# A change to a kernel

A Trainium2 kernel in raw Bass. Each change is traced through the code before it is run; then its result is given, and at the end why.

## The inputs

From the reference program:

~~~python
kernel_name = 'mk_adaln_attn_ffn_d1_seqx_r4_40bc87'
~~~

The reference program's inputs, by name, type and shape:

~~~text
x: float32 [64, 64, 1024]
cond_128: float32 [64, 128]
fside_S_0: float32 [64]
L0_cond_W0: float32 [128, 128]
L0_cond_b0: float32 [128]
L0_cond_W1: float32 [128, 128]
L0_cond_b1: float32 [128]
L0_cond_W2: float32 [128, 8]
L0_cond_b2: float32 [8]
L0_cond_weight: float32 [8, 64, 64, 1]
L0_cond_bias_k: float32 [8, 64]
L0_attn_Wq: float32 [1024, 32, 32]
L0_attn_bq: float32 [32, 32]
L0_attn_Wk: float32 [1024, 32, 1]
L0_attn_bk: float32 [32, 1]
L0_attn_Wv: float32 [1024, 32, 1]
L0_attn_bv: float32 [32, 1]
L0_cond2_weight: float32 [64, 16, 9]
L0_cond2_c_weight: float32 [64, 128]
L0_ffn_packed_weight: uint8 [512, 1024]
L0_ffn_scale: float32 []
L0_ffn_zero_point: float32 []
L0_ffn_bias: float32 [1024]
~~~

## The kernel

This version passes the check below. Parts that the changes do not touch are left out, as marked.

~~~python
import concourse.bass as bass
from concourse import mybir
from contextlib import ExitStack
F32 = mybir.dt.float32
F32R = mybir.dt.float32r
I32 = mybir.dt.int32
U8 = mybir.dt.uint8
U16 = mybir.dt.uint16
ALU = mybir.AluOpType
ACT = mybir.ActivationFunctionType
AX = mybir.AxisListType
P = 128
B, S, D = 64, 64, 1024
DH, NH = 32, 32
KE = 8
R = D // P
G, CG = 4, 16
TAPS, PAD = 9, 4
UB = 4
TU = 2
UT = UB * S
TN = UB // TU
NU = B // UB
NT = NU * TU
SLOTS = 16
SLICES = P // KE
W3 = 3 * DH
MW = P + 1
HALF = D // 2
ZLIM = 1000.0
NXT = 2
NXN = 3
NZ = 7
NP = NU + 1
AT = {}
NCOLS = 0
for _name, _n in (("cond", B), ("w0", P), ("w1", P), ("w2", KE), ("b0", 1), ("b1", 1), ("cbias", G), ("scale", 1), ("zero", 1), ("own", 4), ("b2", KE), ("mixb", P), ("brow", W3)):
    AT[_name] = slice(NCOLS, NCOLS + _n)
    NCOLS += _n
def block_program(nc, xt_in, xc_in, cols, mix_w, wq, wvk, conv_w, ctx_w, packed_t, xn_in, bias_in, out):
    ctx = ExitStack()
    with ctx:
        def sb(name, shape, dt=F32):
            return ctx.enter_context(nc.sbuf_tensor(name, shape, dt))
        def ps(name):
            return ctx.enter_context(nc.psum_tensor(name, [P, 512], F32))
        def sem(name):
            return ctx.enter_context(nc.semaphore(name))
# ... lines 49 to 54 left out
        c_lo = sb("c_lo", [P, UB, G, MW], F32R)
        w3 = sb("w3", [P, R, W3])
        z_own = sb("z_own", [P, 3, TU, W3])
        qkv_bias = sb("qkv_bias", [P, TU, W3])
        prob = sb("prob", [P, TU, DH, DH])
        k_sb = sb("k_sb", [P, TU, DH])
        k_max = sb("k_max", [P, TU])
        k_min = sb("k_min", [P, TU])
        top2 = sb("top2", [P, TU, DH])
        den = sb("den", [P, TU, DH])
        rden = sb("rden", [P, TU, DH])
        o_sb = sb("o_sb", [P, 2, TU, DH])
        o_first = sb("o_first", [P, TU, P + 2])
        u_sb = sb("u_sb", [P, 2, UB * P])
        u_hi = sb("u_hi", [P, 2, R, UT], F32R)
        u_lo = sb("u_lo", [P, 2, R, UT], F32R)
        w_ffn = sb("w_ffn", [P, R, D], F32R)
        cw = sb("cw", [P, 2, G, P])
        cw_hi = sb("cw_hi", [P, 2, G, P], F32R)
        cw_lo = sb("cw_lo", [P, 2, G, P], F32R)
        mix_t = sb("mix_t", [P, NT, 2, S])
        packed = sb("packed", [P, R, HALF], U8)
        low4 = sb("low4", [P, R, HALF], U8)
        rest_hi = sb("rest_hi", [P, P], F32R)
        rest_lo = sb("rest_lo", [P, P], F32R)
        ident = sb("ident", [P, P])
        ones = sb("ones", [P, P])
        cols_sb = sb("cols_sb", [P, NCOLS])
        cond_sb, w0_sb, w1_sb, w2_sb, b0_sb, b1_sb, cbias_sb, sc, zero, own, b2_all, mixb_all, brow_all = (
            cols_sb[:, at] for at in AT.values())
        b2_sb = b2_all[0:B, :]
        mixb_sb = mixb_all[0:KE, :]
        brow_sb = brow_all[0:NH, :]
        att = sb("att", [B, 2, KE])
        att_s = sb("att_s", [B, 3])
        mix_bias = sb("mix_bias", [P, NT])
        u_bias = sb("u_bias", [P, G, B])
        cbs = sb("cbs", [P, G])
        zp = sb("zp", [P, 5])
        zi = sb("zi", [P, 1], I32)
        flag = sb("flag", [1, 2], I32)
        bias3 = sb("bias3", [P, W3])
        early = u_sb[:, :, :].rearrange("p i t -> p (i t)")
        ctx_sb = early[:, 0:G * P].rearrange("p (g o) -> p g o", g=G)
        att_r = early[0:B, G * P:G * P + P].rearrange("b (q k) -> b q k", k=KE)
        h_sb = early[:, 5 * P:6 * P].rearrange("p (n b) -> p n b", n=2)
        att_t = early[:, 6 * P:8 * P].rearrange("p (s b) -> p s b", s=4)
        wq_home = [xt[:, 1, :, :].rearrange("p r t -> p (r t)")] + [xn[:, c, :, :].rearrange("p t l -> p (t l)") for c in range(3)]
        sel = o_c[:, :, :, :, :].rearrange("p i n g d -> p (i n g d)").rearrange("p (q r c) -> p q r c", r=R, c=CG)
        z_late = low4[:, :, :].rearrange("p r q -> p (r q)").bitcast(F32)[:, 0:4 * TU * W3].rearrange("p (a t w) -> p a t w", a=4, t=TU)
        wvk_home = prob[:, 1, 0:16, :].rearrange("p (r q) e -> p r (q e)", r=R)
        mixw = prob[:, 0, 0:8, :].rearrange("p d e -> p (d e)").rearrange("p (q i) -> p q i", i=S)
        p_f = [ps("p_f0"), ps("p_f1")]
        p_conv = [ps("p_conv0"), ps("p_conv1")]
        p_ut = [ps("p_ut0"), ps("p_ut1")]
        p_sm = [ps("p_sm0"), ps("p_sm1")]
        p_mixed = p_ut + p_f
        def qkv(a):
            return p_sm[a % 2][:, 0:TU * W3].rearrange("p (t w) -> p t w", t=TU)
        def z_ps(a):
            if a in (2, 3):
                return p_f[1][:, 0:TU * W3]
            if a in (5, 6):
                return p_sm[1][:, TU * W3:2 * TU * W3]
            return p_sm[a % 2 if a < NZ else (Z_AT[a] + 3) % 2][:, TU * W3:2 * TU * W3]
        def z_sb(a):
            return z_own[:, a % NZ, :, :] if a % NZ < 3 else z_late[:, a % NZ - 3, :, :]
        def top(a):
            return p_sm[a % 2][:, TU * W3:TU * W3 + TU * DH].rearrange("p (t d) -> p t d", t=TU)
        def num(a):
            return p_sm[a % 2][:, TU * W3 + TU * DH:TU * W3 + 2 * TU * DH].rearrange("p (t d) -> p t d", t=TU)
        def o_val(k):
            if k < TU:
                return o_first[:, k, 1:P + 1].rearrange("p (d j) -> p d j", j=4)[:, :, 0]
            return o_sb[:, (k // TU) % 2, k % TU, :]
        def copies(p, g):
            return ((p_f[0], p_ut[0], p_ut[1], p_f[0]), (p_f[0], p_sm[0]) * 2)[p][g][:, 0:TN * MW].rearrange("p (n m) -> p n m", n=TN)
        def col3(a):
            return p_sm[a % 2][:, 4 * W3:5 * W3]
        o_dram = nc.dram_tensor("o_dram", [NU, UT, DH], F32).ap()
        s_small = sem("s_small")
        s_mw = sem("s_mw")
        s_wq = [sem(f"s_wq{i}") for i in range(6)]
        s_wvk = sem("s_wvk")
        s_w3vk = sem("s_w3vk")
        s_cw = sem("s_cw")
        s_ctx = sem("s_ctx")
        s_pk = sem("s_pk")
        s_x = [sem(f"s_xt{i}") for i in range(NXT)]
        s_xn = [sem(f"s_xn{i}") for i in range(NXN)]
        s_bias = sem("s_bias")
        s_xc = [sem(f"s_xcl{i}") for i in range(2)]
        s_out = [sem(f"s_out{i}") for i in range(NXN)]
        s_ow = sem("s_ow")
        s_oc = [sem(f"s_oc{i}") for i in range(2)]
        s_ident = sem("s_ident")
        s_ones = sem("s_ones")
        s_oz = sem("s_oz")
        s_sel = sem("s_sel")
        s_rep = sem("s_rep")
        s_cwh = sem("s_cwh")
        s_cwl = sem("s_cwl")
        s_pe0 = sem("s_pe0")
        s_act0 = sem("s_act0")
        s_att = sem("s_att")
        s_mixb = sem("s_mixb")
        s_b3 = sem("s_b3")
        s_mixed = sem("s_mixed")
        s_mixt = sem("s_mixt")
        s_mixz = sem("s_mixz")
        s_w3 = sem("s_w3")
        s_col = sem("s_col")
        s_colc = sem("s_colc")
        s_zp = sem("s_zp")
        s_cbs = sem("s_cbs")
        s_flag = sem("s_flag")
        s_rest = sem("s_rest")
        s_nib = sem("s_nib")
        s_wf = sem("s_wf")
        s_wfp = sem("s_wfp")
        s_cb = sem("s_cb")
        s_ub = sem("s_ub")
        s_z = sem("s_z")
        s_zc = sem("s_zc")
        s_mix = sem("s_mix")
        s_qb = sem("s_qb")
        s_qkv = sem("s_qkv")
        s_top = sem("s_top")
        s_score = sem("s_score")
        s_sub = sem("s_sub")
        s_exp = sem("s_exp")
        s_den = sem("s_den")
        s_pv = sem("s_pv")
        s_num = sem("s_num")
        s_rden = sem("s_rden")
        s_o = sem("s_o")
        s_xo = sem("s_xo")
        s_xb = sem("s_xb")
        s_add = sem("s_add")
        s_edge = sem("s_edge")
        s_ch = sem("s_ch")
        s_cl = sem("s_cl")
        s_cl1 = sem("s_cl1")
        s_conv = sem("s_conv")
        s_u = sem("s_u")
        s_ut = sem("s_ut")
        s_uh = sem("s_uh")
        s_ul = sem("s_ul")
        s_f = sem("s_f")
        s_res = sem("s_res")
        block = ctx.enter_context(nc.Block())
        Z_AT = {7: 1, 8: 2, 9: 3, 10: 4, 11: 6, 12: 7, 13: 9, 14: 10, 15: 11}
        def unit_at(d):
            return [v for v in Z_AT if Z_AT[v] == d][0]
        def z_before(a):
            return max([a + 1] + [NZ] * (a >= 3) + [v + 1 for v in Z_AT if Z_AT[v] <= a - 3])
        def unit_of(p):
            return max(p - 1, 0)
        def batches(p):
            return range(TN * p, TN * p + TN) if p < TU else range(UB)
        def added(p, g):
            return G * p + g + 1 if p <= TU else 3 * G + 3 * (G * (p - 3) + g + 1)
        def lowered(p, g):
            return G * p + g + 1 if p < TU else G * p + g - 1
        def rows_of(v, p, g):
            n = batches(p)
            return v[:, n[0]:n[-1] + 1, g, :]
        def columns(v, p):
            return v[:, 0:len(batches(p)) * P]
        def ut_view(v, p, g):
            n = batches(p)
            return v[:, unit_of(p) % 2, :, n[0] * S:n[-1] * S + S].rearrange("p r (n g c) -> p g n r c", n=len(n), g=G)[:, g, :, :, :]
        def weights(nibble, half):
            return w_ffn[:, :, 512 * half:512 * half + 512].rearrange("p r (q e) -> p r q e", e=2)[:, :, :, nibble]
        @block.sync
        def _(eng):
            def load_x(u):
                if u >= NXT:
                    eng.wait_ge(s_z, u - NXT + 1)
                eng.dma_start(xt[:, u % NXT, :, :], xt_in[u]).then_inc(s_x[u % NXT], 16)
            def load_n(u):
                if u >= NXN:
                    eng.wait_ge(s_out[u % NXN], 32 * (u // NXN))
                eng.dma_start(xn[:, u % NXN, :, :], xn_in[u].rearrange("t p l -> p t l")).then_inc(s_xn[u % NXN], 16)
            def load_c(u):
                if u >= 2:
                    eng.wait_ge(s_cl, lowered(u - 1, G - 1))
                eng.dma_start(xc[:, u % 2, :, :, :], xc_in[u]).then_inc(s_xc[u % 2], 16)
            def store(k):
                u, t = k // TU, k % TU
                eng.wait_ge(s_res, 2 * k + 2)
                eng.dma_start(out[u, t], xn[:, u % NXN, t, :]).then_inc(s_out[u % NXN], 16)
            def save_o(a, t):
                eng.wait_ge(s_o, TU * a + t + 1)
                eng.dma_start(o_dram[a, t * P:(t + 1) * P, :], o_sb[:, a % 2, t, :]).then_inc(s_ow, 16)
            def spread_o(a):
                eng.wait_ge(s_ow, 32 * a)
                eng.wait_ge(s_add, added(max(a - 1, 1), G - 1))
                for r in range(R if a > 1 else R // 2):
                    eng.dma_start(o_c[r * CG:(r + 1) * CG, a % 2, :, :, :].rearrange("c n g d -> c (n g) d"),
                                  o_dram[a].rearrange("(k c) d -> c k d", c=CG)).then_inc(s_oc[a % 2], 16)
            def load_bias():
                eng.dma_start(bias_n[:, :], bias_in).then_inc(s_bias, 16)
            def load_packed():
                eng.dma_start(packed[:, :, :], packed_t).then_inc(s_pk, 16)
            def load_conv_weights():
                eng.dma_start(cw[:, :, :, :], conv_w).then_inc(s_cw, 16)
            def load_context():
                eng.dma_start(ctx_sb[:, :, :], ctx_w).then_inc(s_ctx, 16)
            def load_wq(n, r, c, at):
                eng.dma_start(wq_home[c][:, at:at + len(r) * D], wq[:, r[0]:r[-1] + 1, :]).then_inc(s_wq[n], 16)
            eng.dma_start(cols_sb[:, :], cols).then_inc(s_small, 16)
# ... lines 267 to 318 left out
            for i in range(5, NU + 2):
                d = i - 2
                if i < NU:
                    save_o(i, 0)
                    save_o(i, 1)
                if i - 3 in Z_AT.values() and unit_at(i - 3) + 2 < NU:
                    load_x(unit_at(i - 3) + 2)
                if i < NU:
# ... lines 327 to 338 left out
            for n in range(NXN):
                eng.wait_ge(s_out[n], 32 * len(range(n, NU, NXN)) + (16 if n == (NU - 1) % NXN else 0))
        @block.gpsimd
        def _(eng):
# ... lines 343 to 349 left out
            def add_o(p, g):
# ... lines 351 to 354 left out
                if g == 0:
                    eng.wait_ge(s_xc[b % 2], 16 * (b // 2 + 1))
                    eng.wait_ge(s_oc[b % 2], 16 * R * ((b + 1) // 2))
                else:
                    eng.wait_ge(s_add, added(p, g - 1))
                eng.tensor_tensor(x4[:, :, :, 0:3], x4[:, :, :, 0:3], o.unsqueeze(3).broadcast_to([P, UB, DH, 3]), ALU.add).then_inc(s_add, 1)
                if p == TU:
                    return
                eng.tensor_tensor(x4[0:64, :, :, 3], x4[0:64, :, :, 3], o[0:64], ALU.add).then_inc(s_add, 1)
                eng.wait_ge(s_add, added(p, g) - 2)
                eng.tensor_tensor(x0[64:P, :, :, 0], x0[64:P, :, :, 0], o[64:P], ALU.add).then_inc(s_add, 1)
            def c_low(p, g):
                if p >= TU:
                    eng.wait_ge(s_add, added(p, min(g + 1, G - 1)))
                eng.wait_ge(s_ch, G * p + g + 1)
                if p >= TU:
                    eng.wait_ge(s_conv, G * (p - 1) + g + 1)
                eng.tensor_tensor(rows_of(c_lo, p, g), rows_of(xc[:, unit_of(p) % 2, :, :, :], p, g),
                                  rows_of(c_hi, p, g).bitcast(F32), ALU.subtract).then_inc(s_cl, 1)
            def x_bias(k):
                u = k // TU
                if k % TU == 0 and u:
                    eng.wait_ge(s_add, added(u + 1, G - 1))
                eng.wait_ge(s_xn[u % NXN], 16 * (u // NXN + 1))
                if k == 0:
                    eng.wait_ge(s_bias, 16)
                x = xn[:, u % NXN, k % TU, :]
                eng.tensor_tensor(x, x, bias_n[:, :], ALU.add).then_inc(s_xb, 1)
            def x_o(k):
                u, t = k // TU, k % TU
                eng.wait_ge(s_xb, k + 1)
                eng.wait_ge(s_o, k + 1)
                runs = xn[:, u % NXN, t, :].rearrange("p (d e) -> p d e", d=DH)
                eng.tensor_tensor(runs, runs, o_val(k).unsqueeze(2).broadcast_to([P, DH, D // DH]), ALU.add).then_inc(s_xo, 1)
            def quarter_of_weights():
                eng.wait_ge(s_nib, 1)
                eng.wait_ge(s_zp, 5)
                eng.tensor_scalar(weights(0, 1), low4[:, :, 256:512], zp[:, 4:5], None, ALU.add).then_inc(s_wfp, 1)
            def split_conv_weights():
                eng.wait_ge(s_cw, 16)
                eng.tensor_copy(cw_hi[:, :, :, :], cw[:, :, :, :]).then_inc(s_cwh, 1)
                eng.wait_ge(s_cwh, 1)
                eng.tensor_tensor(cw_lo[:, :, :, :], cw[:, :, :, :], cw_hi[:, :, :, :].bitcast(F32), ALU.subtract).then_inc(s_cwl, 1)
# ... lines 398 to 459 left out
        def _(eng):
            eng.dma_start(mixw, mix_w).then_inc(s_mw, 16)
            for n, bias in enumerate((b0_sb, b1_sb)):
                eng.wait_ge(s_pe0, n + 1)
                eng.activation(h_sb[:, n, :], p_sm[0][:, 64 * n:64 * n + 64], ACT.Gelu, bias=bias).then_inc(s_act0, 1)
            eng.wait_ge(s_att, 2)
            eng.activation(att[:, 1, :], att[:, 0, :], ACT.Exp, scale=-1.0, bias=att_s[:, 0:1], accum_out=att_s[:, 1:2]).then_inc(s_act0, 1)
            eng.wait_ge(s_wvk, 16)
            eng.activation(w3[:, :, DH:W3], wvk_home, ACT.Copy).then_inc(s_w3vk, 1)
            for j in range(4):
                eng.wait_ge(s_mixed, j + 1)
# ... lines 471 to 476 left out
            def convert_weights(half, part):
                eng.wait_ge(s_nib, half + 1)
                eng.wait_ge(s_zp, 5)
                eng.activation(weights(half, part), (low4, packed)[half][:, :, 256 * part:256 * part + 256], ACT.Identity, bias=zp[:, 4:5]).then_inc(s_wf, 1)
            def z_copy(a):
                eng.wait_ge(s_z, a + 1)
                if a >= NZ:
                    eng.wait_ge(s_mix, a - NZ + 1)
                if a == 0:
                    for t in range(TU):
                        ins = eng.activation(z_sb(0)[:, t, :], p_conv[t][:, 0:W3], ACT.Copy)
                    ins.then_inc(s_zc, 1)
                else:
                    eng.activation(z_sb(a).rearrange("p t w -> p (t w)"), z_ps(a), ACT.Copy).then_inc(s_zc, 1)
            def exp(a, t):
                eng.wait_ge(s_sub, TU * a + t + 1)
                flat = prob[:, t, :, :].rearrange("p d e -> p (d e)")
                eng.activation(flat, flat, ACT.Exp, scale=float(DH) ** -0.5).then_inc(s_exp, 1)
            def c_high(p, g):
                eng.wait_ge(s_add, added(p, g))
                if p == TU and g == 0:
                    eng.wait_ge(s_edge, 2)
                if p >= TU:
                    eng.wait_ge(s_conv, G * (p - 1) + g + 1)
                eng.activation(rows_of(c_hi, p, g), rows_of(xc[:, unit_of(p) % 2, :, :, :], p, g), ACT.Copy).then_inc(s_ch, 1)
            def u_copy(p, g):
                eng.wait_ge(s_conv, G * p + g + 1)
                if G * p + g >= 2:
                    eng.wait_ge(s_ut, G * p + g - 1)
                else:
                    eng.wait_ge(s_ub, G)
                for i, n in enumerate(batches(p)):
                    bat = UB * unit_of(p) + n
                    ins = eng.activation(u_sb[:, g % 2, i * P:(i + 1) * P], p_conv[g % 2][:, i * P:(i + 1) * P], ACT.Identity,
                                         bias=u_bias[:, g, bat:bat + 1], scale=sc)
                ins.then_inc(s_u, 1)
            def u_high(p, g):
                eng.wait_ge(s_ut, G * p + g + 1)
                b = unit_of(p)
                if b >= 2:
                    eng.wait_ge(s_f, 4 * (b - 1))
                eng.activation(ut_view(u_hi, p, g), columns(p_ut[g % 2], p).rearrange("p (n r c) -> p n r c", n=len(batches(p)), r=R), ACT.Copy).then_inc(s_uh, 1)
            def bias_of_u():
                eng.wait_ge(s_cb, 1)
                eng.wait_ge(s_cbs, 1)
                for g in range(G):
                    eng.activation(u_bias[:, g, :], p_ut[0][:, B * g:B * g + B], ACT.Identity, bias=cbs[:, g:g + 1], scale=sc).then_inc(s_ub, 1)
            def load_x6():
                eng.wait_ge(s_z, 5)
                eng.dma_start(xt[:, 0, :, :], xt_in[6]).then_inc(s_x[0], 16)
            def spread_half():
                eng.wait_ge(s_ow, 32)
                eng.wait_ge(s_add, TU * G)
                for r in range(R // 2, R):
                    eng.dma_start(o_c[r * CG:(r + 1) * CG, 1, :, :, :].rearrange("c n g d -> c (n g) d"),
                                  o_dram[1].rearrange("(k c) d -> c k d", c=CG)).then_inc(s_oc[1], 16)
            eng.wait_ge(s_ident, 2)
            eng.activation(sel[:, :, :, :], ident[:, :].rearrange("p (q c) -> p q c", c=CG).unsqueeze(2).broadcast_to([P, TN * G, R, CG]), ACT.Copy).then_inc(s_sel, 1)
            z_copy(0)
            convert_weights(0, 0)
            exp(0, 0)
            exp(0, 1)
            bias_of_u()
            z_copy(1)
            convert_weights(1, 0)
            c_high(0, 0)
            convert_weights(1, 1)
            c_high(0, 1)
            c_high(0, 2)
            u_copy(0, 0)
            u_high(0, 0)
            u_copy(0, 1)
            c_high(0, 3)
            z_copy(2)
            u_high(0, 1)
            c_high(1, 0)
            exp(1, 0)
            u_copy(0, 2)
            exp(1, 1)
            u_copy(0, 3)
            u_high(0, 2)
            c_high(1, 1)
            z_copy(3)
            c_high(1, 2)
            u_copy(1, 0)
            u_high(0, 3)
            z_copy(4)
            c_high(1, 3)
            u_copy(1, 1)
            spread_half()
            load_x6()
            u_high(1, 0)
            u_copy(1, 2)
            exp(2, 0)
            c_high(2, 0)
            z_copy(5)
            c_high(2, 1)
            u_high(1, 1)
            exp(2, 1)
            c_high(2, 2)
            u_copy(1, 3)
            u_copy(2, 0)
            c_high(2, 3)
            u_high(1, 2)
            z_copy(6)
            u_high(1, 3)
            u_copy(2, 1)
            u_copy(2, 2)
            u_high(2, 0)
            u_high(2, 1)
            u_copy(2, 3)
            u_high(2, 2)
            u_high(2, 3)
            z_copy(7)
            exp(3, 0)
            c_high(3, 0)
            exp(3, 1)
            c_high(3, 1)
            c_high(3, 2)
            u_copy(3, 0)
            u_copy(3, 1)
            u_copy(3, 2)
            c_high(3, 3)
            u_high(3, 0)
            u_high(3, 1)
            u_copy(3, 3)
            u_high(3, 2)
            u_high(3, 3)
            c_high(4, 0)
            exp(4, 0)
            z_copy(8)
            c_high(4, 1)
            c_high(4, 2)
            exp(4, 1)
            u_copy(4, 0)
            c_high(4, 3)
            u_copy(4, 1)
            u_high(4, 0)
            u_copy(4, 2)
            u_high(4, 1)
            u_copy(4, 3)
            u_high(4, 2)
            exp(5, 0)
            u_high(4, 3)
            for p in range(5, NP):
                a = unit_of(p) + 1
                c_high(p, 0)
                if a < NU:
                    exp(a, 1)
                c_high(p, 1)
                c_high(p, 2)
                if p - 2 in Z_AT.values():
                    z_copy(unit_at(p - 2))
                c_high(p, 3)
                u_copy(p, 0)
                u_copy(p, 1)
                u_high(p, 0)
                u_high(p, 1)
                u_copy(p, 2)
                u_copy(p, 3)
                u_high(p, 2)
# ... lines 638 to 641 left out
        def _(eng):
            eng.wait_ge(s_small, 16)
            eng.wait_ge(s_pe0, 3)
            eng.scalar_tensor_tensor(out=att[:, 0, :], in0=p_sm[0][0:B, 128:128 + KE], scalar=-1.0, in1=b2_sb, op0=ALU.mult, op1=ALU.subtract).then_inc(s_att, 1)
            eng.wait_ge(s_att, 1)
            eng.tensor_reduce(att_s[:, 0:1], att[:, 0, :], AX.X, ALU.min).then_inc(s_att, 1)
# ... lines 648 to 651 left out
            eng.wait_ge(s_pe0, 4)
            eng.tensor_tensor(att_t[:, :, :], p_sm[0][:, 192:192 + B].unsqueeze(1).broadcast_to([P, 4, B]),
                              own.unsqueeze(2).broadcast_to([P, 4, B]), ALU.mult).then_inc(s_att, 1)
            def sum_heads(n, r, c, at):
                eng.wait_ge(s_wq[n], 16)
                eng.tensor_reduce(w3[:, r[0]:r[-1] + 1, 0:DH],
                                  wq_home[c][:, at:at + len(r) * D].rearrange("p (t d h) -> p t d h", t=len(r), h=NH),
                                  AX.X, ALU.add).then_inc(s_w3, len(r))
            sum_heads(0, (0, 1), 0, 0)
            eng.wait_ge(s_pe0, 5)
            eng.tensor_copy(bias3[:, :], p_sm[1][:, 0:W3]).then_inc(s_b3, 1)
            eng.wait_ge(s_pe0, 6)
            for h in range(2):
                eng.tensor_copy(mix_bias[h * S:h * S + S, :], p_sm[0][h * S:h * S + S, 256 + h:256 + B:2]).then_inc(s_mixb, 1)
            sum_heads(1, (2, 3), 1, 0)
            eng.tensor_scalar(zp[:, 1:2], zero, ZLIM, -ZLIM, ALU.min, ALU.max).then_inc(s_zp, 1)
            eng.tensor_scalar(cbs[:, :], cbias_sb, sc, None, ALU.mult).then_inc(s_cbs, 1)
            eng.wait_ge(s_zp, 1)
# ... lines 670 to 685 left out
            def down(v):
                return v.unsqueeze(2).broadcast_to([P, DH, DH])
            def along(v):
                return v.unsqueeze(1).broadcast_to([P, DH, DH])
            def bias_of_qkv(a):
                if a == 0:
                    eng.wait_ge(s_col, 1)
                for t in range(TU):
                    eng.scalar_tensor_tensor(out=qkv_bias[:, t, :], in0=col3(a if a else 1), scalar=mix_bias[:, TU * a + t:TU * a + t + 1],
                                             in1=bias3[:, :], op0=ALU.mult, op1=ALU.add).then_inc(s_qb, 1)
                if a == 0:
                    eng.tensor_copy(col3(0), col3(1)).then_inc(s_colc, 1)
            def softmax_top(a):
# ... lines 699 to 701 left out
                eng.wait_ge(s_qb, TU * (a + 1))
                eng.tensor_tensor(k_sb[:, :, :], qkv(a)[:, :, 2 * DH:W3], qkv_bias[:, :, 2 * DH:W3], ALU.add).then_inc(s_qkv, 1)
                eng.tensor_tensor(qkv(a)[:, :, 0:2 * DH], qkv(a)[:, :, 0:2 * DH], qkv_bias[:, :, 0:2 * DH], ALU.add).then_inc(s_qkv, 1)
                q, k = qkv(a)[:, :, 0:DH], k_sb[:, :, :]
                eng.wait_ge(s_qkv, 2 * a + 1)
                for dst, op in ((k_max, ALU.max), (k_min, ALU.min)):
                    eng.tensor_reduce(dst[:, :], k, AX.X, op).then_inc(s_top, 1)
                eng.wait_ge(s_qkv, 2 * a + 2)
# ... lines 710 to 712 left out
                eng.wait_ge(s_top, 5 * a + 4)
                eng.tensor_tensor(top(a), top(a), top2[:, :, :], ALU.max).then_inc(s_top, 1)
            def score(a, t):
                eng.tensor_tensor(prob[:, t, :, :], down(qkv(a)[:, t, 0:DH]), along(k_sb[:, t, :]), ALU.mult).then_inc(s_score, 1)
            def subtract(a, t):
                eng.wait_ge(s_score, TU * a + t + 1)
                eng.wait_ge(s_top, 5 * a + 5)
                eng.tensor_tensor(prob[:, t, :, :], prob[:, t, :, :], down(top(a)[:, t, :]), ALU.subtract).then_inc(s_sub, 1)
            def sum_exp(a, t):
                eng.wait_ge(s_exp, TU * a + t + 1)
                eng.tensor_reduce(den[:, t, :], prob[:, t, :, :], AX.X, ALU.add).then_inc(s_den, 1)
            def times_v(a, t):
                eng.wait_ge(s_den, TU * a + t + 1)
                eng.tensor_tensor(prob[:, t, :, :], prob[:, t, :, :], along(qkv(a)[:, t, DH:2 * DH]), ALU.mult).then_inc(s_pv, 1)
            def sum_v(a, t):
                eng.wait_ge(s_pv, TU * a + t + 1)
                eng.tensor_reduce(num(a)[:, t, :], prob[:, t, :, :], AX.X, ALU.add).then_inc(s_num, 1)
            def divide(a, t):
# ... lines 731 to 734 left out
                if a == 0:
                    eng.wait_ge(s_oz, 1)
                    eng.tensor_tensor(o_first[:, t, 1:P + 1].rearrange("p (d j) -> p d j", j=4), num(0)[:, t, :].unsqueeze(2).broadcast_to([P, DH, 4]),
                                      rden[:, t, :].unsqueeze(2).broadcast_to([P, DH, 4]), ALU.mult).then_inc(s_o, 1)
                    return
                if a >= 3:
                    eng.wait_ge(s_xo, TU * (a - 1))
                    eng.wait_ge(s_ow, 32 * (a - 2))
                eng.tensor_tensor(o_val(k), num(a)[:, t, :], rden[:, t, :], ALU.mult).then_inc(s_o, 1)
            def add_first(p, g):
                if p == 0 and g == 0:
                    eng.wait_ge(s_xc[0], 16)
                eng.wait_ge(s_rep, G * p + g + 1)
                x = rows_of(xc[:, 0, :, :, :], p, g)
                eng.tensor_tensor(x, copies(p, g), x, ALU.add).then_inc(s_add, 1)
            def add_edges():
                eng.wait_ge(s_xc[1], 16)
                eng.wait_ge(s_oc[1], 16 * R)
                for rows, at in ((slice(0, 64), 1), (slice(64, P), 0)):
                    x = xc[rows, 1, :, :, at:at + P].rearrange("p n g (d j) -> p n g d j", j=4)[:, :, :, :, 3 * at]
                    eng.tensor_tensor(x, x, o_c[rows, 1, :, :, :], ALU.add).then_inc(s_edge, 1)
            def c_low(p, g):
                eng.wait_ge(s_ch, G * p + g + 1)
                eng.wait_ge(s_conv, G * (p - 1) + g + 1)
                eng.tensor_tensor(rows_of(c_lo, p, g), rows_of(xc[:, unit_of(p) % 2, :, :, :], p, g),
                                  rows_of(c_hi, p, g).bitcast(F32), ALU.subtract).then_inc(s_cl1, 1)
            def turn_u(p, g):
                eng.wait_ge(s_u, G * p + g + 1)
                if G * p + g >= 2:
                    eng.wait_ge(s_ul, G * p + g - 1)
                else:
                    eng.wait_ge(s_add, g + 2)
                eng.transpose(columns(p_ut[g % 2], p), columns(u_sb[:, g % 2, :], p)).then_inc(s_ut, 1)
            def u_low(p, g):
                eng.wait_ge(s_uh, G * p + g + 1)
                eng.tensor_tensor(ut_view(u_lo, p, g), columns(p_ut[g % 2], p).rearrange("p (n r c) -> p n r c", n=len(batches(p)), r=R),
                                  ut_view(u_hi, p, g).bitcast(F32), ALU.subtract).then_inc(s_ul, 1)
            def finish(k, half):
                eng.wait_ge(s_f, 2 * k + half + 1)
                if half == 0:
                    eng.wait_ge(s_xo, k + 1)
                    eng.wait_ge(s_xb, k + 1)
                x = xn[:, (k // TU) % NXN, k % TU, 512 * half:512 * half + 512]
                eng.tensor_tensor(x, p_f[half][:, :], x, ALU.add).then_inc(s_res, 1)
            def attend(a, t):
                sum_exp(a, t)
                times_v(a, t)
                sum_v(a, t)
                divide(a, t)
            def scores(a):
                softmax_top(a)
                for t in range(TU):
                    score(a, t)
                    subtract(a, t)
            pairs, low = packed[:, :, :].bitcast(U16), low4[:, :, :].bitcast(U16)
            def low_nibbles():
                eng.wait_ge(s_pk, 16)
                eng.tensor_scalar(low, pairs, 0x0F0F, None, ALU.bitwise_and).then_inc(s_nib, 1)
            def high_nibbles():
                eng.wait_ge(s_nib, 1)
                eng.tensor_scalar(pairs, pairs, 4, 0x0F0F, ALU.logical_shift_right, ALU.bitwise_and).then_inc(s_nib, 1)
# ... lines 796 to 922 left out
            subtract(5, 0)
            turn_u(4, 2)
            finish(5, 0)
            turn_u(4, 3)
            u_low(4, 2)
            u_low(4, 3)
            for i in range(5, NU + 2):
                a, b, d = i, i - 1, i - 2
                if a < NU:
                    score(a, 1)
                    subtract(a, 1)
                finish(TU * d - 1, 1)
                if a < NU:
                    sum_exp(a, 0)
                    sum_exp(a, 1)
                    times_v(a, 0)
                    times_v(a, 1)
                    sum_v(a, 0)
                finish(TU * d, 0)
                if a < NU:
                    divide(a, 0)
                    sum_v(a, 1)
                    divide(a, 1)
                if a + 1 < NU:
                    softmax_top(a + 1)
                if b < NU:
                    turn_u(b + 1, 0)
                    turn_u(b + 1, 1)
                finish(TU * d, 1)
                if b < NU:
                    u_low(b + 1, 0)
                    u_low(b + 1, 1)
                if a + 1 < NU:
                    score(a + 1, 0)
                if b < NU:
                    turn_u(b + 1, 2)
                if a + 1 < NU:
                    subtract(a + 1, 0)
                if b < NU:
                    turn_u(b + 1, 3)
                    u_low(b + 1, 2)
                finish(TU * d + 1, 0)
                if b < NU:
                    u_low(b + 1, 3)
            finish(NT - 1, 1)
        @block.tensor
        def _(eng):
            mm = eng.matmul
            def keep_busy(bank, n):
                for _ in range(n):
                    mm(bank[:, 0:P], ones[:, :], ones[:, :], start=True, stop=True)
            def project(a, t, half=None):
                if t == 0 and not half:
                    eng.wait_ge(s_x[a % NXT], 16 * (a // NXT + 1))
                    if a == 1:
                        eng.wait_ge(s_colc, 1)
                    if a in (3, 6):
                        eng.wait_ge(s_zc, a)
                    if a == 4:
                        eng.wait_ge(s_add, TU * G)
                    if a in (4, 5):
                        eng.wait_ge(s_o, TU * (a - 3))
                    if a >= NZ:
                        eng.wait_ge(s_o, TU * (Z_AT[a] + 2))
                for r in range(R) if half is None else range(4 * half, 4 * half + 4):
                    last = mm(z_ps(a)[:, t * W3:(t + 1) * W3], xt[:, a % NXT, r, t * P:(t + 1) * P], w3[:, r, :], start=(r == 0), stop=(r == R - 1))
                if t == TU - 1 and half != 0:
                    last.then_inc(s_z, 1)
            def mix(a):
                eng.wait_ge(s_zc, a + 1 if a < 2 else 5 if a == 2 else z_before(a))
                if a >= 2:
                    eng.wait_ge(s_o, TU * (a - 1))
                for t in range(TU):
                    last = mm(qkv(a)[:, t, :], mix_t[:, TU * a + t, :, :].rearrange("p h s -> p (h s)"), z_sb(a)[:, t, :], start=True, stop=True)
                last.then_inc(s_mix, 1)
            def conv(p, g):
                if p == 0 and g == 0:
                    eng.wait_ge(s_cwl, 1)
                if G * p + g >= 2:
                    eng.wait_ge(s_u, G * p + g - 1)
                if p == TU and g < 2:
                    eng.wait_ge(s_cl1, g + 1)
                else:
                    eng.wait_ge(s_cl, lowered(p, g))
                n = 0
                for shift in range(2):
                    for w, src in ((cw_hi, c_hi), (cw_hi, c_lo), (cw_lo, c_hi)):
                        last = mm(columns(p_conv[g % 2], p), w[:, shift, g, :], rows_of(src, p, g)[:, :, shift:shift + P], start=(n == 0), stop=(n == 5))
                        n += 1
                last.then_inc(s_conv, 1)
            def product(k, half, r, u, **flags):
                t = k % TU
                return mm(p_f[half][:, :], u[:, (k // TU) % 2, r, t * P:(t + 1) * P], w_ffn[:, r, 512 * half:512 * half + 512], **flags)
            def open_bank(k, half):
                if k:
                    eng.wait_ge(s_res, 2 * k + half - 1)
                elif half == 0:
                    eng.wait_ge(s_add, TU * G - 1)
                else:
                    eng.wait_ge(s_zc, 4)
                product(k, half, 0, u_hi, start=True, stop=False)
            def linear(k, slot):
                half, n = slot // 4, slot % 4
                if slot == 0:
                    if k == 0:
                        eng.wait_ge(s_wf, 2)
                        eng.wait_ge(s_rest, 2)
                    eng.wait_ge(s_ul, G * (k + 1 if k < TU else k // TU + 2))
                    open_bank(k, 0)
                for r in (2 * n, 2 * n + 1):
                    if r:
                        product(k, half, r, u_hi, start=False, stop=False)
                    if r < R - 1:
                        product(k, half, r, u_lo, start=False, stop=False)
                    else:
                        if half == 0:
                            if k == 0:
                                eng.wait_ge(s_wf, 3)
                                eng.wait_ge(s_wfp, 1)
                            open_bank(k, 1)
                            with eng.If(inexact != 0):
                                for q in range(R):
                                    for u in (u_hi, u_lo):
                                        for w in (rest_hi, rest_lo):
                                            for h in range(2):
                                                mm(p_f[h][:, :], u[:, (k // TU) % 2, q, (k % TU) * P:(k % TU) * P + P],
                                                   w[:, :].unsqueeze(1).broadcast_to([P, 4, P]), start=False, stop=False)
                        product(k, half, r, u_lo, start=False, stop=True).then_inc(s_f, 1)
            def context():
                eng.wait_ge(s_ctx, 16)
                for g in range(G):
                    last = mm(p_ut[0][:, B * g:B * g + B], ctx_sb[:, g, :], cond_sb, start=True, stop=True)
                last.then_inc(s_cb, 1)
            def copy_o(p, g):
                if g == 0:
                    eng.wait_ge(s_o, p + 1)
                    if p == 0:
                        eng.wait_ge(s_sel, 1)
                        eng.wait_ge(s_ub, G)
                if p or g == 3:
                    eng.wait_ge(s_add, 1 if p == 0 else max(G, G + g - 1))
                for n in range(TN):
                    for h in range(2):
                        last = mm(copies(p, g)[h * S:h * S + S, n, :], sel[:, n * G + g, 4 * h:4 * h + 4, :].rearrange("p r c -> p (r c)"),
                                  o_first[:, p, h:h + MW], start=True, stop=True)
                last.then_inc(s_rep, 1)
            eng.wait_ge(s_small, 16)
            mm(p_sm[0][:, 0:B], w0_sb, cond_sb, start=True, stop=True).then_inc(s_pe0, 1)
            eng.wait_ge(s_act0, 1)
            mm(p_sm[0][:, B:2 * B], w1_sb, h_sb[:, 0, :], start=True, stop=True).then_inc(s_pe0, 1)
            eng.wait_ge(s_act0, 2)
            mm(p_sm[0][0:B, 128:128 + KE], h_sb[:, 1, :], w2_sb, start=True, stop=True).then_inc(s_pe0, 1)
            eng.wait_ge(s_att, 4)
            eng.wait_ge(s_ident, 2)
            eng.transpose(p_sm[0][:, 192:192 + B], att_r[:, :, :].rearrange("b q k -> b (q k)"), ident[0:B, 0:B]).then_inc(s_pe0, 1)
            eng.wait_ge(s_ones, 1)
            mm(p_sm[1][:, 0:W3], ones[0:NH, :], brow_sb, start=True, stop=True).then_inc(s_pe0, 1)
            eng.wait_ge(s_att, 5)
            eng.wait_ge(s_mw, 16)
            for n in range(4):
                for j in range(4):
                    rows = slice(32 * j, 32 * j + 32)
                    for h in range(2):
                        last = mm(p_mixed[j][h * S:h * S + S, P * n:P * n + P].rearrange("p (s t) -> p s t", s=4), mixw[rows, n, :], att_t[rows, :, h::2],
                                  start=True, stop=True)
                    if n == 3:
                        last.then_inc(s_mixed, 1)
            mm(p_sm[0][:, 256:256 + B], mixb_sb, att_t[0:KE, 0, :], start=True, stop=True).then_inc(s_pe0, 1)
            keep_busy(p_conv[0], 7)
            eng.wait_ge(s_x[0], 16)
            eng.wait_ge(s_w3vk, 1)
            eng.wait_ge(s_b3, 1)
            eng.wait_ge(s_mixb, 2)
            for r in range(R):
                eng.wait_ge(s_w3, r + 1)
                last = mm(col3(1), ones[:, :], w3[:, r, :], start=(r == 0), stop=(r == R - 1))
                if r == R - 1:
                    last.then_inc(s_col, 1)
                for t in range(TU):
                    last = mm(p_conv[t][:, 0:W3], xt[:, 0, r, t * P:(t + 1) * P], w3[:, r, :], start=(r == 0), stop=(r == R - 1))
            last.then_inc(s_z, 1)
            eng.wait_ge(s_colc, 1)
            eng.wait_ge(s_mixt, 8)
            mix(0)
            project(2, 0, 0)
            project(1, 0, 0)
            project(2, 0, 1)
            project(1, 0, 1)
            context()
            project(2, 1, 0)
            project(1, 1, 0)
            project(1, 1, 1)
            eng.wait_ge(s_flag, 1)
            inexact = eng.value_load(flag[0:1, 0:1], min_val=0, max_val=1)
            copy_o(0, 0)
            mix(1)
            copy_o(0, 1)
            project(2, 1, 1)
            copy_o(0, 2)
            conv(0, 0)
            copy_o(0, 3)
            conv(0, 1)
            copy_o(1, 0)
            copy_o(1, 1)
            conv(0, 2)
            conv(0, 3)
            project(3, 0, 0)
            copy_o(1, 2)
            project(3, 0, 1)
            conv(1, 0)
            copy_o(1, 3)
            project(3, 1, 0)
            project(4, 0, 0)
            project(3, 1, 1)
            conv(1, 1)
            project(4, 0, 1)
            project(4, 1, 0)
            project(4, 1, 1)
            conv(1, 2)
            mix(2)
            project(5, 0, 0)
            project(5, 0, 1)
            project(5, 1, 0)
            linear(0, 0)
            linear(0, 1)
            project(5, 1, 1)
            linear(0, 2)
            linear(0, 3)
            linear(0, 4)
            linear(0, 5)
            project(6, 0, 0)
            project(6, 0, 1)
            conv(1, 3)
            conv(2, 0)
            project(6, 1, 0)
            linear(0, 6)
            project(6, 1, 1)
            linear(0, 7)
            conv(2, 1)
            conv(2, 2)
            linear(1, 0)
            mix(3)
            conv(2, 3)
            linear(1, 1)
            linear(1, 2)
            project(7, 0)
            linear(1, 3)
            linear(1, 4)
            linear(1, 5)
            linear(1, 6)
            project(7, 1)
            linear(1, 7)
            mix(4)
            linear(2, 0)
            linear(2, 1)
            linear(2, 2)
            conv(3, 0)
            linear(2, 3)
            linear(2, 4)
            linear(2, 5)
            linear(2, 6)
            linear(2, 7)
            conv(3, 1)
            conv(3, 2)
            project(8, 0)
            project(8, 1)
            linear(3, 0)
            conv(3, 3)
            linear(3, 1)
            linear(3, 2)
            linear(3, 3)
            linear(3, 4)
            linear(3, 5)
            linear(3, 6)
            linear(3, 7)
            conv(4, 0)
            linear(4, 0)
            linear(4, 1)
            linear(4, 2)
            linear(4, 3)
            linear(4, 4)
            linear(4, 5)
            conv(4, 1)
            linear(4, 6)
            mix(5)
            linear(4, 7)
            conv(4, 2)
            linear(5, 0)
            linear(5, 1)
            conv(4, 3)
            linear(5, 2)
            linear(5, 3)
            linear(5, 4)
# ... lines 1216 to 1218 left out
            for d in range(3, NU):
                if d in Z_AT.values():
                    project(unit_at(d), 0)
                    project(unit_at(d), 1)
# ... lines 1223 to 1247 left out
def kernel(**inputs):
# ... lines 1249 to 1251 left out
    def arr(name):
        return np.asarray(inputs[name])
# ... lines 1254 to 1265 left out
    mixb[0:KE] = np.tile(arr("L0_cond_bias_k"), (1, 2))
    brow = np.zeros((P, W3), np.float32)
    brow[0:NH, 0:DH] = arr("L0_attn_bq").T
    brow[0, DH:2 * DH] = arr("L0_attn_bv").reshape(DH)
# ... lines 1270 to 1272 left out
    def rows(v):
        return np.broadcast_to(v.reshape(1, -1), (P, v.size))
    small = {"cond": arr("cond_128").T, "w0": arr("L0_cond_W0"), "w1": arr("L0_cond_W1"), "w2": arr("L0_cond_W2"),
             "b0": arr("L0_cond_b0").reshape(P, 1), "b1": arr("L0_cond_b1").reshape(P, 1),
             "cbias": np.tile(arr("fside_S_0").reshape(G, CG).T, (R, 1)),
# ... lines 1278 to 1294 left out
    for name, a in arrays.items():
        arrays[name] = a = np.ascontiguousarray(a)
        args[name] = nc.dram_tensor(name + "_in", a.shape, mybir.dt.from_np(a.dtype), kind="ExternalInput").ap()
    args["out"] = nc.dram_tensor("out_0", (NU, TU, P, D), F32, kind="ExternalOutput").ap()
# ... lines 1299 to 1302 left out
~~~

## The check

Each version is built for the chip and then run in the instruction-level simulator with its race detector on. The run must end, and the outputs must be finite and agree with the reference within bounds. A version can fail by a data race, a semaphore race, a deadlock, NaN or inf, wrong values, a read of memory that it has not written, or a refusal by the build. The simulator fills memory that was never written with NaN and refuses most reads of bytes that still belong to an earlier tile. The race detector takes semaphore waits and drains, with what follows from them, as order. Queue order serves between TensorE's matmuls and transposes, except in the row-tile case below; on another engine it does not order a compute instruction's write after an earlier compute instruction's read, whatever the distance. It also counts as data races, when nothing orders them, two engines on one PSUM bank and 32-partition quadrant, reads included; two matmuls from different row tiles of one tiling mode into one bank and quadrant; and two Pool instructions in which different Q7 cores both read or both write the same 16 partitions, the cores being counted from each operand's start partition. A wait on an engine's compute instruction covers its earlier compute instructions. Most reads of SBUF or PSUM bytes last written under another tensor's name are refused, padding included.

## Change 1, to the kernel above

~~~diff
--- before.py
+++ after.py
@@ -112,11 +112,9 @@
         def qkv(a):
             return p_sm[a % 2][:, 0:TU * W3].rearrange("p (t w) -> p t w", t=TU)
         def z_ps(a):
-            if a in (2, 3):
+            if 2 <= a < NZ:
                 return p_f[1][:, 0:TU * W3]
-            if a in (5, 6):
-                return p_sm[1][:, TU * W3:2 * TU * W3]
-            return p_sm[a % 2 if a < NZ else (Z_AT[a] + 3) % 2][:, TU * W3:2 * TU * W3]
+            return p_sm[1 if a < NZ else (Z_AT[a] + 3) % 2][:, TU * W3:2 * TU * W3]
         def z_sb(a):
             return z_own[:, a % NZ, :, :] if a % NZ < 3 else z_late[:, a % NZ - 3, :, :]
         def top(a):
@@ -207,7 +205,7 @@
         def unit_at(d):
             return [v for v in Z_AT if Z_AT[v] == d][0]
         def z_before(a):
-            return max([a + 1] + [NZ] * (a >= 3) + [v + 1 for v in Z_AT if Z_AT[v] <= a - 3])
+            return max([a + 1] + [v + 1 for v in Z_AT if Z_AT[v] <= a - 3])
         def unit_of(p):
             return max(p - 1, 0)
         def batches(p):
@@ -561,15 +559,16 @@
             u_copy(1, 0)
             u_high(0, 3)
             z_copy(4)
+            load_x6()
+            z_copy(5)
+            z_copy(6)
             c_high(1, 3)
             u_copy(1, 1)
             spread_half()
-            load_x6()
             u_high(1, 0)
             u_copy(1, 2)
             exp(2, 0)
             c_high(2, 0)
-            z_copy(5)
             c_high(2, 1)
             u_high(1, 1)
             exp(2, 1)
@@ -578,7 +577,6 @@
             u_copy(2, 0)
             c_high(2, 3)
             u_high(1, 2)
-            z_copy(6)
             u_high(1, 3)
             u_copy(2, 1)
             u_copy(2, 2)
@@ -976,12 +974,8 @@
                     eng.wait_ge(s_x[a % NXT], 16 * (a // NXT + 1))
                     if a == 1:
                         eng.wait_ge(s_colc, 1)
-                    if a in (3, 6):
+                    if 3 <= a < NZ:
                         eng.wait_ge(s_zc, a)
-                    if a == 4:
-                        eng.wait_ge(s_add, TU * G)
-                    if a in (4, 5):
-                        eng.wait_ge(s_o, TU * (a - 3))
                     if a >= NZ:
                         eng.wait_ge(s_o, TU * (Z_AT[a] + 2))
                 for r in range(R) if half is None else range(4 * half, 4 * half + 4):
@@ -989,7 +983,7 @@
                 if t == TU - 1 and half != 0:
                     last.then_inc(s_z, 1)
             def mix(a):
-                eng.wait_ge(s_zc, a + 1 if a < 2 else 5 if a == 2 else z_before(a))
+                eng.wait_ge(s_zc, z_before(a))
                 if a >= 2:
                     eng.wait_ge(s_o, TU * (a - 1))
                 for t in range(TU):
@@ -1019,7 +1013,7 @@
                 elif half == 0:
                     eng.wait_ge(s_add, TU * G - 1)
                 else:
-                    eng.wait_ge(s_zc, 4)
+                    eng.wait_ge(s_zc, NZ)
                 product(k, half, 0, u_hi, start=True, stop=False)
             def linear(k, slot):
                 half, n = slot // 4, slot % 4
@@ -1132,8 +1126,8 @@
             conv(1, 0)
             copy_o(1, 3)
             project(3, 1, 0)
+            project(3, 1, 1)
             project(4, 0, 0)
-            project(3, 1, 1)
             conv(1, 1)
             project(4, 0, 1)
             project(4, 1, 0)
@@ -1143,20 +1137,20 @@
             project(5, 0, 0)
             project(5, 0, 1)
             project(5, 1, 0)
+            project(5, 1, 1)
+            project(6, 0, 0)
+            project(6, 0, 1)
+            project(6, 1, 0)
+            project(6, 1, 1)
             linear(0, 0)
             linear(0, 1)
-            project(5, 1, 1)
             linear(0, 2)
             linear(0, 3)
             linear(0, 4)
             linear(0, 5)
-            project(6, 0, 0)
-            project(6, 0, 1)
             conv(1, 3)
             conv(2, 0)
-            project(6, 1, 0)
             linear(0, 6)
-            project(6, 1, 1)
             linear(0, 7)
             conv(2, 1)
             conv(2, 2)
~~~

### Trace

1. The diff, hunk by hunk.
- `z_ps`: z of units 2..6 all go to `p_f[1]` columns 0:192. Before, 4 used `p_sm[0]` and 5, 6 used `p_sm[1]`. Unit 1 stays in `p_sm[1]`; units 7 and up are unchanged.
- `z_before`: the `[NZ] * (a >= 3)` term goes.
- ACT queue: `load_x6`, `z_copy(5)` and `z_copy(6)` move to just after `z_copy(4)`, ahead of `c_high(1, 3)` and `spread_half`.
- `project`: units 3..6 wait `s_zc >= a`. The `s_add` 8 wait of unit 4 and the `s_o` waits of 4 and 5 go.
- `mix`: waits `z_before(a)` for all a.
- `open_bank(0, 1)`: `s_zc` 4 becomes 7.
- PE queue: `project(3,1,1)` moves ahead of `project(4,0,0)`; all of projects 5 and 6 come before `linear(0, 0)`.

2. `p_f[1]` as a single slot. `z_copy(a)` waits `s_z >= a+1` and adds 1 to `s_zc`, in order 0..6. Project 3 waits `s_zc` 3, so `z_copy(2)` has read the bank. Project 4 waits 4, after project 3 is complete in the new PE order. Project 5 waits 5 and project 6 waits 6. Does any project start a unit while the previous one is partly accumulated? The order 3,1,1 before 4,0,0 and 5,1,1 before 6,0,0 says no.

3. Accumulation bits in `p_f[1]`. `start=(r == 0)` clears the bits of the whole bank on its quadrants, as the Trainium skill's PSUM page says. Within a unit, t=0 runs r=0..7 before t=1 begins, and the convs and `mix(2)` in between write other banks. Unit 2 is interleaved only with project 1 in `p_sm[1]`, `context` in `p_ut[0]` and copies in `p_f[0]`/`p_ut`. No open group loses its bits.

4. `p_f[1]` handed over to the FFN. `open_bank(0, 1)` runs inside `linear(0, 3)` at r=7 and now waits `s_zc` 7, so `z_copy(6)` is done. Project 6 is already issued ahead of it. Later uses wait `s_res` as before. `copies` never names `p_f[1]`; its early use as `p_mixed[3]` lies before `s_mixt` 8, waited ahead of `mix(0)`.

5. Does the new ACT position deadlock? ACT sits at `z_copy(5)` until project 5 ends. Ahead of project 5 on PE:
- `conv(1,1)`: `s_u` 4 and `s_cl` 6. `u_copy(0,0..3)` and `c_high(1,1)` precede `z_copy(3)`.
- `conv(1,2)`: `s_u` 5 and `s_cl` 7. `u_copy(1,0)` and `c_high(1,2)` precede `z_copy(4)`.
- `mix(2)`: `z_before(2)` = 3, and `s_o` 2.
- project 5: `s_zc` 5 and `s_x[1]` 48.
Project 6 needs `s_zc` 6 and `s_x[0]` 64; `load_x6` is issued before `z_copy(5)` and waits `s_z` 5, which `z_copy(4)` already waited for. None of these needs `c_high(1,3)`, `u_copy(1,1)` or `spread_half`. No cycle on these printed lines.

6. The load of x5. `load_x(5)` waits `s_z >= 4`, but its place in the sync queue is left out. A cycle would need it behind something fed by `c_high(1,3)`, such as `load_c(2)` (`s_cl` 8). `s_z` 4 comes well before that, and nothing printed shows such an order.

7. After `z_copy(6)`: `spread_half` waits `s_ow` 32 and `s_add` 8, neither fed by later ACT work. PE passes `linear(0,0)`..`(0,5)`, whose last new wait is `s_zc` 7, then `conv(1,3)` waits `s_u` 6 from `u_copy(1,1)`, reached after `z_copy(6)`. `u_copy(1,1)` needs `s_conv` 6 from `conv(1,1)`, already done. The chain closes.

8. xt slot 0 under unit 6: `s_z` 5 means project 4 has completed, so its reads of the slot are over. Slot 1 is governed by `load_x(5)` with `s_z` 4. Both hold.

9. z storage. `z_copy(3..6)` write 768 bytes each in `z_late`, 3072 bytes of `low4`. Could the earlier copies 5 and 6 overtake `quarter_of_weights`, which reads `low4[:, :, 256:512]`? That same instruction reads bytes 256..511, which `z_copy(3)` overwrites in its unchanged place, so the ordering needed for `z_copy(3)` already covers 5 and 6. ACT's own `convert_weights(0, 0)` is ordered before by the chain through `s_ub`, DVE and PE ahead of `z_copy(3)`. Names agree, since `z_late` is a view of `low4`.

10. `mix` after the weaker waits. `mix(3)` waits 4, with z3 present, and writes `p_sm[1]`; copies 5 and 6 no longer read that bank, and `s_o` 4 covers DVE's unit 1. `z_before(4)` = 8 because `Z_AT[7]` = 1, so `z_copy(7)`, which reads `p_sm[0]`, precedes `mix(4)`. `z_before(5)` = 9. `mix(0)` and `mix(1)` keep 1 and 2. The removed `s_o` waits of projects 4 and 5 guarded `p_sm` banks those projects no longer touch.

11. The removed `s_add` 8 wait. `copies(1, 3)` is `p_sm[0]`, read by `add_first(1, 3)` on DVE; `mix(2)` writes `p_sm[0]` next. Formerly project 4 waited `s_add` 8 ahead of `mix(2)`. What still orders them? `conv(1,2)` reaches `s_add` 7 through `s_cl` 7, `s_ch` 7 and `c_high(1,2)`: one short. It also reaches `s_ut` 3 through `s_u` 5 and `u_copy(1,0)`, and project 4's `s_zc` 4 passes `u_high(0,2)`, again `s_ut` 3. So the pair is ordered if `add_first(1,3)` stands before `turn_u(0,2)` on the DVE queue, and is a bank race otherwise. The DVE order there is left out.

12. Feasibility of that order: `add_first(1,3)` needs `copy_o(1,3)`, behind `conv(1,0)`, which needs `s_u` 3 and `s_cl` 5; neither needs `turn_u(0,2)`. So the safe order is possible without a cycle, and so is the unsafe one. Printed lines do not decide it.

13. Operands: `p_f[1][:, 0:192]` has the same shape as the old slices, and ACT may read PSUM. No tensor is added.

14. Weighing. Slot reuse, waits, queue order and hand-over form one consistent scheme. The riskiest access is `mix(2)` writing `p_sm[0]` after `copy_o(1, 3)`; the printed closing lines reach `s_add` 7 and `s_ut` 3, and the rest depends on unseen DVE order. A data race there is the main alternative. With no fault proved on the printed lines, the forecast is a pass with that reservation.

Verdict before the run: it passes the check (chance of passing: 62 in 100).

### Result

The version failed with a data race.

~~~text
PsumBankConflict: PSUM bank conflict (core 0): PE WRITE(p_sm0) and the earlier DVE READ(p_sm0) both use PSUM bank 6, partitions 0-31, and nothing orders them: the earlier instruction is DVE instruction #76 and engine PE is only synchronized with DVE instructions through #75.
Prior Instruction I-2261 : DVE TensorTensor wait:S[s_rep]>=8 out=[dt.float32@xc_set+1419:[[4128, 128], [516, 2], [1, 129]]] in=[dt.float32@p_sm0_set:[[512, 128], [1, 258]], dt.float32@xc_set+1419:[[4128, 128], [516, 2], [1, 129]]] op=AluOpType.add  update:S[s_add]++1
Current Instruction I-3760 :  PE Matmult wait:S[s_o]>=2 out=[dt.float32@p_sm0_set:[[512, 128], [1, 96]]] in=[dt.float32@z_own_set+384:[[576, 128], [1, 96]], dt.float32@mix_t_set+512:[[4096, 128], [1, 128]]] start_tensor_calc=True stop_tensor_calc=True tile_size=(128, 128) tile_position=(0, 0) 
~~~

## Trying a fix

Step 11 found this: DVE #76, waiting `s_rep` 8, is `add_first(1, 3)` reading `p_sm0`; PE I-3760, waiting `s_o` 2, is `mix(2)`, synchronized only through #75. Project 4's dropped `s_add` 8 wait ordered them; `mix(2)`, now the endangered writer, must take it.

~~~diff
--- before.py
+++ after.py
@@ -985,4 +985,6 @@
             def mix(a):
                 eng.wait_ge(s_zc, z_before(a))
+                if a == 2:
+                    eng.wait_ge(s_add, TU * G)
                 if a >= 2:
                     eng.wait_ge(s_o, TU * (a - 1))
~~~

`s_add` 8 is the increment of `add_first(1, 3)`, so `mix(2)` then follows that read. `copy_o(1, 3)` is already ahead on PE, and the old wait stood even earlier, so this wait should add no cycle. What remains is a fault the race hid: `load_x(5)` likely precedes `load_c(2)`, but that order is left out, and the earlier `z_copy(5)` would block ACT if it does not. A pass is the likelier outcome. Chance of passing: 82 in 100.

The patched version passed the check.

The pass confirms that `mix(2)` was short of one `s_add` count, though the patched version was not run on a chip. It cures the race: the write waits for the bank's last reader. "must take it" is too strong: the same wait anywhere between `copy_o(1, 3)` and `mix(2)` on PE would serve. The forecast guessed at left-out sync lines.

## Why change 1 failed

The rule comes from the Trainium skill's PSUM page: two engines on one bank and quadrant must be ordered. Before the change, project 4 stood ahead of `mix(2)` on the PE queue, so its wait protected that later write too. Here the bytes overlap as well: columns 0:258 are read and 0:192 written.

A chip would be exposed too: nothing printed makes PE wait for that read, and the page says colliding reads mostly return wrong data. Whether the two meet in time was not run.

The trace in hindsight. Step 11 found the pair and counted `s_add` 7 as "one short", then offered `s_ut` 3 as a possible cover "if `add_first(1,3)` stands before `turn_u(0,2)`". The message refutes that cover. Step 14 turned the open question into "no fault proved" and forecast a pass. Its claim that the waits form "one consistent scheme" is false, since none of them on PE up to `mix(2)` covers the eighth add.

The printed code gave a warning, not a proof. The kernel above carried an explicit `s_add` 8 wait between `copy_o(1, 3)` and `mix(2)`; the diff deletes it, and no printed wait that replaces it names the eighth add.

Step 3's lists are incomplete. `mix(1)` also stands inside unit 2, ahead of `project(2, 1, 1)`, and `copy_o(1, 2)` and `copy_o(1, 3)` stand inside unit 3. They write `p_sm[1]`, `p_f[0]` and `p_sm[0]`, not `p_f[1]`, so the step's conclusion holds.

To carry over. When a wait is removed because its own instruction no longer needs it, list the later instructions on that queue that it also ordered. Check that some other wait, on that count or on anything that follows it, still puts each of them after the access it must follow.
